# A change to a kernel

A Trainium2 kernel in Tile. Each change is traced through the code before it is run; then its result is given, and at the end why.

## The inputs

From the reference program:

~~~python
kernel_name = 'mk_perceiver_d1_seqx_r4_887c45'
~~~

The reference program's inputs, by name, type and shape:

~~~text
x: float32 [16, 64, 1024]
ctx_1024: float32 [16, 1601, 256]
mask_SxS2_ff0: float32 [64, 1601]
L0_attn_w_gate: float32 [2752, 1024]
L0_attn_w_up: float32 [2752, 1024]
L0_attn_w_down: float32 [1024, 2752]
L0_ffn_router_w: float32 [8, 1024]
L0_ffn_router_b: float32 [8]
L0_ffn_A: float32 [8, 16, 1024]
L0_ffn_Bm: float32 [8, 1024, 16]
~~~

## The kernel

This version passes the check below. Parts that the changes do not touch are left out, as marked.

~~~python
import math
from contextlib import ExitStack
import concourse.bass as bass
import concourse.tile as tile
from concourse import mybir
from concourse.masks import make_identity
from concourse._compat import with_exitstack
F32 = mybir.dt.float32
I32 = mybir.dt.int32
# ... lines 10 to 15 stand in the diff
PSUM = bass.MemoryType.PSUM
P = 128
B, S, D = 16, 64, 1024
T, C = 1601, 256
HD = 32
NT = B * S // P
NTC = (T + P - 1) // P
TL = T - (NTC - 1) * P
PARTS = [(0, 289), (289, 801), (801, 1089), (1089, T)]
NCH = len(PARTS)
I = 2752
IC = 344
NIC = I // IC
NH = D // P
NIB = (I + P - 1) // P
NCC = NIC // 2
NB = NIB // 2
PARTS_D = [(0, 3), (3, 6), (6, 9), (9, NB)]
HC = D // 2
WC = 3 * HC
GW, DW = NCC * (NH // 2) * IC, NB * HC
NU = 16
assert I % 2 == 0
K_ZERO = I // 2
E, R = 8, 16
SCALING = 8.0 / R
EPS = 1e-5
# ... lines 43 to 58 left out
):
    nc = tc.nc
    const = ctx.enter_context(tc.tile_pool(name="const", bufs=1))
    dram = ctx.enter_context(
        tc.tile_pool(name="dram", bufs=1, space=bass.MemoryType.DRAM)
    )
    small = ctx.enter_context(tc.tile_pool(name="small", bufs=4))
    ident = const.tile([P, P], F32, name="ident")
    make_identity(nc, ident)
    neg_half = const.tile([P, 1], F32, name="neg_half")
    nc.gpsimd.memset(neg_half, -0.5)
# ... lines 70 to 79 left out
    class Norm:
        def __init__(self, xt, name):
            self.xt, self.name = xt, name
            self.st = small.tile([P, 2, 6], F32, tag="st", name=f"st_{name}")
        def half(self, j):
            dve.bn_stats(self.st[:, j, :], self.xt[:, j * 512 : (j + 1) * 512])
        def end(self):
            name = self.name
            mv = small.tile([P, 2], F32, tag="mv", name=f"mv_{name}")
            dve.bn_aggr(mv, self.st)
            ve = small.tile([P, 1], F32, tag="ve", name=f"ve_{name}")
            dve.tensor_scalar(ve, mv[:, 1:2], EPS, None, ALU.add)
            rstd = small.tile([P, 1], F32, tag="rstd", name=f"rstd_{name}")
# ... lines 93 to 95 left out
    def new_pool(stack, name, bufs, side="left", space=bass.MemoryType.SB):
        return stack.enter_context(
            tc.tile_pool(name=name, bufs=bufs, side=side, space=space, reuse_waits="tile")
# ... lines 99 to 124 left out
    def sums_in(u):
        (w, _), n = sum_columns(u)
        sums[u] = twp.tile([P, 4, DW // NU], F32, tag="tw", name=f"tw{u}")[:, :, :n]
        pool.dma_start(sums[u], w)
    def sums_made(u):
        b11, b12, b21, b22 = (sums[u][:, j, :] for j in range(4))
        pool.tensor_tensor(b12, b12, b11, ALU.subtract)
        pool.tensor_tensor(b22, b22, b12, ALU.subtract)
        pool.tensor_tensor(b11, b22, b11, ALU.subtract)
        pool.tensor_tensor(b21, b21, b22, ALU.subtract)
    def sums_out(u):
        (_, t), _ = sum_columns(u)
        pool.dma_start(t, sums[u])
# ... lines 138 to 144 left out
    def load_kv(b):
# ... lines 146 to 148 left out
        for h in range(2):
            rows = ctx_t[b, h * P : (h + 1) * P]
# ... lines 151 to 167 left out
    def scaled_rows(i, norm, engine):
        xn = xnp.tile([P, 2, 4, 4, HD], F32, tag="xn", name=f"xn{i}")
# ... lines 170 to 186 left out
    class Group:
# ... lines 188 to 191 left out
        def scores(self, c, spare=False):
# ... lines 193 to 202 left out
            t0, t1 = PARTS[c]
# ... lines 204 to 210 left out
            for g in range(4):
                rows = slice(g * HD, (g + 1) * HD)
# ... lines 213 to 220 left out
        def masked(self, c, heads=range(4)):
            t0, t1 = PARTS[c]
            for g in heads:
                dve.tensor_tensor_reduce(
# ... lines 225 to 227 left out
                    scale=1.0,
# ... lines 229 to 231 left out
                    accum_out=self.mx[:, g, c : c + 1],
# ... lines 233 to 236 left out
        def softmax(self, g):
            act.activation(
                self.sc[g], self.sc[g], AF.Exp, bias=self.nm[:, g : g + 1], scale=1.0,
                accum_out=self.sums[:, g : g + 1],
            )
        def turn(self, heads):
            copies, rest = [], None
# ... lines 244 to 278 left out
        def keep(self):
# ... lines 280 to 293 left out
    def finish_tile(i, h, home=ps_t, tag="pt"):
        if h == 0:
            att[i] = xnp.tile([P, 2, 4, 4, HD], F32, tag="xn", name=f"att{i}")
        rows = att[i][:, h]
        pt = home.tile([P, 4, P], F32, tag=tag, name=f"pto{i}_{h}")
        for r in range(4):
            pe.transpose(
                pt[:, r, :], oT[i][:, h, r].rearrange("p b s -> p (b s)"), ident
            )
        def add():
            pool.tensor_tensor(
                rows, rows, rs_tok[i][:, h].unsqueeze(3).to_broadcast([P, 4, 4, HD]),
                ALU.mult,
            )
            xv = x[i].rearrange("p (h g r d) -> p h r g d", h=2, g=4, r=4)
            pool.tensor_tensor(xv[:, h], xv[:, h], rows, ALU.add)
        return (rows, pt.rearrange("p r (g d) -> p r g d", g=4)), add
# ... lines 311 to 314 left out
    norm = Norm(x[0], "q0")
    for j in range(2):
        norm.half(j)
    norm.end()
    xn = scaled_rows(0, norm, dve)
    warm = ps_t.tile([P, 4, P], F32, tag="pt", name="warm")
    for _ in range(24):
        pe.transpose(warm[:, 0, :], ident, ident)
    for h in range(2):
        turn_queries(0, xn, h)
    for group, c in [(groups[0], c) for c in range(NCH)] + [(groups[1], c) for c in range(2)]:
        group.scores(c, spare=c % 2 == 1)
        if c % 2 == 0:
            for _ in range(4):
                pe.transpose(group.ps[3][:, 3 * P :], ident, ident)
# ... lines 330 to 332 left out
    first, first_xn = (xnp, otp), {}
    for n in range(ng):
# ... lines 335 to 337 left out
        if m == 2 and i < NT:
# ... lines 339 to 341 left out
        if n == ng - 3:
            for j in range(2):
                x[j] = xp.tile([P, D], F32, tag="x", name=f"x{j}_f")
                sp_queue.dma_start(x[j], xs[j])
        for d in range(2):
            add = None
            long = (groups[n + 1], 2 * d + 1) if n + 1 < ng and n + d > 0 else None
            short = (groups[n + 1 + d], 2 - 2 * d) if n + 1 + d < ng else None
            if long:
                long[0].scores(long[1])
            if i < NT and d == 1 and m >= 6:
                turn_queries(i, xn, m - 6)
            if n > 8 and 3 <= 2 * m + d <= 4:
                copy, add = finish_tile(i - 2, 1 - d)
                act.copy(*copy)
            copies = group.turn((2 * d, 2 * d + 1))
            on_act = 3 if last else 5
            for copy in copies[:on_act]:
                act.copy(*copy)
            if long:
                long[0].masked(long[1], (3, 0, 1, 2))
            for copy in copies[on_act:]:
                dve.tensor_copy(*copy)
            if short:
                short[0].scores(short[1])
                short[0].masked(short[1])
            if d == 0:
                for g in (2, 3):
                    group.softmax(g)
            elif n + 1 < ng:
                for g in range(2):
                    groups[n + 1].softmax(g)
            if add:
                add()
            if n > 0:
# ... lines 377 to 387 stand in the diff
                if (m, d) in ((4, 0), (5, 0)):
                    norm.half(m - 4)
# ... lines 390 to 395 stand in the diff
                norm.half(0)
                norm.half(1)
                norm.end()
                dve.tensor_scalar(xn, x[d], norm.mean, norm.rstd, ALU.subtract, ALU.mult)
                first_xn[d] = xn
    early.close()
    ring = new_pool(ffn, "ring", 6)
    hsp = new_pool(ffn, "hS", 2)
    sp = {0: new_pool(ffn, "s0", 2)}
# ... lines 405 to 413 stand in the diff
        xdp = new_pool(ffn, "xd", 1)
        selp = new_pool(ffn, "sel", 1)
        mw = new_pool(ffn, "moe_w", 1)
        mp = new_pool(ffn, "moe", 1)
        rp = new_pool(ffn, "route", 2)
        marks = ps_o.tile([P, 512], F32, tag="po", name="marks").bitcast(I32)
        ra_sb = mw.tile([P, NH, E + E * R], F32, name="ra_sb")
        nc.scalar.dma_start(ra_sb, ra)
        bm_sb = mw.tile([E * R, D], F32, name="bm_sb")
# ... lines 423 to 431 stand in the diff
    A21 = S3
    PRODUCTS = {
        1: (A11, (0, 0)), 2: (A12, (0, 2)), 3: (S4, (0, 3)), 4: (A22, (1, 2)),
        5: (S1, (1, 1)), 6: (S2, (1, 3)), 7: (S3, (1, 0)),
    }
    ORDER = [6, 1, 2, 5, 7, 3, 4]
    def weight_part(k, quarter, c0, c1, name):
        w = ring.tile([P, WC], F32, tag="w", name=name)[:, : c1 - c0]
        summed, q = quarter
# ... lines 441 to 447 stand in the diff
            for j in range(4):
                pe.transpose(pt[:, j, :], src()[:, j * P : (j + 1) * P], ident)
# ... lines 450 to 479 stand in the diff
        for c in range(NCC):
            box = {}
            banks = {p: plan.hold("pg") for p in ORDER}
            held_u, opening = plan.hold("u"), plan.hold("opening")
            def unit(p, c=c, box=box):
                factor, quarter = PRODUCTS[p]
                w = weight_part(
                    k, quarter, c * 4 * IC, (c + 1) * 4 * IC, f"w_{name}_{c}_{p}"
                )
                pg = ps_g.tile([P, HC], F32, tag="pg", name=f"pg_{name}_{c}_{p}")
                box[p] = pg[:, :IC]
                for j in range(NH // 2):
                    pe.matmul(
                        box[p], hS[n][:, factor, j, :], w[:, j * IC : (j + 1) * IC],
                        start=(j == 0), stop=(j == NH // 2 - 1),
                    )
            def home(i, half, c=c):
                return s[i][:, (half * NCC + c) * IC : (half * NCC + c + 1) * IC]
            def summed(dst, q0, q1, box=box, c=c, home=home):
                if dst == "u":
                    box[dst] = tmu.tile([P, HC], F32, tag="u", name=f"u_{name}_{c}")[:, :IC]
                elif dst not in box and not gated:
                    box[dst] = home(*dst)
                elif dst not in box:
                    box[dst] = tmv.tile([P, IC], F32, tag="v", name=f"v_{name}_{c}_{dst}")
                if q1:
                    dve.tensor_tensor(box[dst], box[q0], box[q1], ALU.add)
                else:
                    act.copy(box[dst], box[q0])
            def end(dst, box=box, home=home):
                rows = home(*dst)
                if gated:
                    pool.tensor_tensor(rows, rows, box[dst], ALU.mult)
                else:
                    act.activation(rows, rows, AF.Silu)
            def sum_task(args, deps, frees=(), takes=None, engine="DVE", f=summed):
                return add(
                    engine, 0.44, lambda: f(*args), deps, 0, takes=takes, frees=frees
                )
            def ended(dst, dep, frees=None, c=c, f=end):
                i, half = dst
                done[i][half * NCC + c] = add(
                    "POOL" if gated else "ACT", 0.9 if gated else 0.44, lambda: f(dst),
                    [dep] + (gated or []), 0, frees=frees,
                )
            t = {}
            for j, p in enumerate(ORDER):
                t[p] = add(
                    "PE", 2.32, lambda p=p, f=unit: f(p),
                    first(p) + ([t[ORDER[j - 1]]] if j else []), rank,
                    takes=(banks[p], None if j else opening),
                    frees=(
                        opening if p == 7 else None,
# ... lines 533 to 535 left out
            c11, c12, c21, c22 = (i1, 0), (i1, 1), (i2, 0), (i2, 1)
            held = {q: plan.hold("v") if gated else None for q in (c11, c12, c21, c22)}
# ... lines 538 to 543 left out
                (c21, 7, "u"), [t["12"], t[7]], (banks[7], held_u), held[c21]
            )
            t["22"] = sum_task((c22, 5, c21), [t["21"]], banks[5], held[c22])
            ended(c22, t["22"], held[c22])
            ended(c12, sum_task((c12, 3, c12), [t["12"], t[3]], banks[3]), held[c12])
            ended(
                c21, sum_task((c21, 4, c21), [t["22"], t[4]], banks[4]), held[c21]
            )
        return done
# ... lines 553 to 559 stand in the diff
                if i == i1:
                    hS[n] = hsp.tile([P, 7, NH // 2, P], F32, tag="hS", name=f"hS{n}")
                pool.memset(s[i][:, I:], 0.0)
                if i not in first_xn:
                    nc.sync.dma_start(s[i][:, D : 2 * D], xs[i])
            if i == i1:
                held_h[n] = plan.hold("hS")
            t = add(
                "POOL", 0.1, start, after(i), rank,
                takes=held_h[n] if i == i1 else None,
            )
            if i == i2:
                t.deps.append(began)
# ... lines 573 to 580 stand in the diff
                    quad_turned(
# ... lines 582 to 588 stand in the diff
            return lambda: engine.tensor_tensor(
                *(hS[n][:, q].rearrange("p k t -> p (k t)") for q in (dst, q0, q1)), op
# ... lines 591 to 600 stand in the diff
        box = {}
        def magnitudes():
            for j, i in enumerate(pair):
                a[j] = selp.tile([P, I], F32, tag=f"a{j}", name=f"a{i}")
                rank = selp.tile([P, I], I16, tag=f"rank{j}", name=f"rank{n}_{j}")
                box[f"rank{j}"], box[f"keep{j}"] = rank, rank.bitcast(BF16)
                dve.tensor_scalar(
                    a[j].bitcast(I32), s[i][:, :I].bitcast(I32), 0x7FFFFFFF, None,
# ... lines 609 to 615 stand in the diff
            box["over"] = small.tile([P, 2], F32, tag="over", name=f"over{n}")
        t = add("DVE", 3.4, magnitudes, gated[pair[0]] + gated[pair[1]] + after, 1)
        upped = up([t])
        for bit in range(30, -1, -1):
            def below():
                dve.tensor_scalar(
                    box["junk0"], a[0], box["cand"][:, 0:1].bitcast(F32),
                    float(-K_ZERO), ALU.is_lt, ALU.add,
                    accum_out=box["over"][:, 0:1],
# ... lines 625 to 631 stand in the diff
                gone = marks[:, 2 * bit : 2 * bit + 2]
                dve.tensor_scalar(
                    gone, box["over"], 0.0, float(1 << bit), ALU.is_ge, ALU.mult
                )
                cand = small.tile([P, 2], I32, tag="cand", name=f"cand{n}_{bit}")
                dve.scalar_tensor_tensor(
                    cand, box["cand"], (1 << bit) >> 1, gone,
                    ALU.bitwise_or, ALU.bitwise_xor,
                )
                box["cand"] = cand
                box["over"] = small.tile([P, 2], F32, tag="over", name=f"over{n}_{bit}")
# ... lines 643 to 688 stand in the diff
                    rows, keep = (
                        q[:, :I].rearrange("p (h c) -> p h c", h=2)[
                            :, :, c * IC : (c + 1) * IC
                        ]
                        for q in (s[i], box[f"keep{j}"])
                    )
                    pool.tensor_tensor(rows, rows, keep, ALU.mult)
                deps = [t, upped[i][c], upped[i][NCC + c]]
                kept[i].append(add("POOL", 1.8, zero, deps, 0))
            marked[j] = kept[i]
            kept[i] = kept[i] * 2
        return kept, t
    def turned(pair, rank, upped):
        done = {i: [] for i in pair}
        for q in range(0, NIB, 4):
            n = min(4, NIB - q)
            chunks = range(q * P // IC, min(NIC - 1, ((q + n) * P - 1) // IC) + 1)
            for i in pair:
                box, px = {}, plan.hold("px")
                def turn(q=q, n=n, i=i, box=box):
                    pt = px_tile([P, 4, P], f"ptd_{i}_{q}")
                    for c in range(q, q + n):
                        pe.transpose(
                            pt[:, c - q, :], s[i][:, c * P : (c + 1) * P], ident
                        )
                    box["pt"] = pt
                def copy(q=q, n=n, i=i, box=box):
                    act.copy(
                        s[i][:, q * P : (q + n) * P],
                        box["pt"][:, :n, :].rearrange("p c t -> p (c t)"),
                    )
                t = add(
                    "PE", 0.12 * n + 0.1, turn, [upped[i][c] for c in chunks], rank, takes=px
                )
                done[i] += [add("ACT", 0.52, copy, [t], 0, frees=px)] * n
        return done
    def down(pair, n, rank, turns):
# ... lines 726 to 731 stand in the diff
            if quarter == S1:
                return box["S1"][:, b0 * P : b1 * P]
            i, half = {
                A11: (i1, 0), S2: (i1, 0), A12: (i1, 1), S4: (i1, 1), S3: (i2, 0),
                A22: (i2, 1),
            }[quarter]
            return s[i][:, (half * NB + b0) * P : (half * NB + b1) * P]
        def turned(i, half, j):
            b0, b1 = PARTS_D[j]
            return turns[i][half * NB + b0 : half * NB + b1]
        def summed(j, dst, q0, q1, op):
            if dst == S1 and "S1" not in box:
                box["S1"] = sump.tile([P, NB * P], F32, tag="S1", name=f"S1_{n}")
            pool.tensor_tensor(rows(dst, j), rows(q0, j), rows(q1, j), op)
        def unit(p, j):
            quarter, weight = PRODUCTS[p]
            b0, b1 = PARTS_D[j]
            if j == 0:
                box[p] = ps_g.tile([P, HC], F32, tag="pg", name=f"pd_{n}_{p}")
            if p == 1 and j == 0:
                for i in pair:
                    x[i] = xdp.tile([P, D], F32, tag=f"x{i % 2}", name=f"xd{i}")
                    nc.sync.dma_start(x[i], xs[i])
            w = weight_part(2, weight, b0 * HC, b1 * HC, f"w_d{n}_{p}_{j}")
            for b in range(b0, b1):
                pe.matmul(
                    box[p], rows(quarter, j)[:, (b - b0) * P : (b - b0 + 1) * P],
                    w[:, (b - b0) * HC : (b - b0 + 1) * HC],
                    start=(b == 0), stop=(b == NB - 1),
                )
        def task(engine, cost, f, args, deps, rank=0, **kw):
# ... lines 763 to 769 stand in the diff
            box["u"] = tmu.tile([P, HC], F32, tag="u", name=f"u_d{n}")
            act.copy(box["u"], box[1])
        def end_u():
            dve.tensor_tensor(box["u"], box[6], box["u"], ALU.add)
        def to_x(i, half, what, engine):
            xo = x[i][:, half * HC : (half + 1) * HC]
            engine.tensor_tensor(xo, box[what], xo, ALU.add)
        sums = {
            5: sum_tasks(
                S1, A21, A22, ALU.add, lambda j: turned(i2, 0, j) + turned(i2, 1, j)
            )
        }
        sums[7] = sum_tasks(
            S3, A11, A21, ALU.subtract, lambda j: [sums[5][j]] + turned(i1, 0, j)
        )
        t, parts = {}, []
        def product(p, ready):
            t[p] = []
            for j, (b0, b1) in enumerate(PARTS_D):
                deps = ready(j) + parts[-1:]
                t[p].append(
# ... lines 791 to 797 stand in the diff
        product(1, lambda j: turned(i1, 0, j))
        sums[6] = sum_tasks(
            S2, S1, A11, ALU.subtract, lambda j: [t[1][j], sums[5][j], sums[7][j]]
        )
        product(5, lambda j: [sums[5][j]])
        product(7, lambda j: [sums[7][j]])
        product(6, lambda j: [sums[6][j]])
        product(2, lambda j: turned(i1, 1, j))
        sums[3] = sum_tasks(
            S4, A12, S2, ALU.subtract, lambda j: [t[2][j], t[6][j], sums[6][j]]
        )
        product(3, lambda j: [sums[3][j]])
        product(4, lambda j: turned(i2, 1, j))
        rows_of = {11: (i1, 0), 12: (i1, 1), 21: (i2, 0), 22: (i2, 1)}
        ends = {}
        def added(q, what, frees=(), engine="DVE"):
            deps = ([ends[q]] if q in ends else []) + t[what][-1:]
            ends[q] = task(
                engine, 0.6 if engine == "DVE" else 1.25, to_x,
                (*rows_of[q], what, dve if engine == "DVE" else pool), deps, frees=frees,
            )
        added(11, 1)
        added(12, 5)
        added(22, 5, banks[5])
        added(22, 7)
        added(21, 7, banks[7])
        t["p1"] = task("ACT", 0.52, start_u, (), t[1] + [ends[11]], frees=banks[1], takes=held_u)
        t["u"] = [task("DVE", 0.6, end_u, (), t[6] + [t["p1"]], frees=banks[6])]
        for q in (12, 21, 22):
            added(q, "u", held_u if q == 22 else (), "POOL")
# ... lines 828 to 834 stand in the diff
            return rp.tile([P, width], F32, tag=name, name=f"{name}_{i}")
        def first_largest(v, nm, name):
            eq, n, one = row(f"eq{name}"), row(f"n{name}"), row(f"one{name}")
            dve.tensor_scalar(eq, v, nm, 0.0, ALU.add, ALU.is_equal)
            dve.tensor_tensor_scan(n, eq, eq, 0.0, ALU.add, ALU.max)
# ... lines 840 to 846 stand in the diff
                pe.matmul(
                    pl, h3T()[:, k, :], ra_sb[:, k, :],
                    start=(k == 0), stop=(k == NH - 1),
                )
# ... lines 851 to 857 stand in the diff
            p = row("p")
            act.activation(p, box["lg"], AF.Exp, bias=box["nm"], scale=1.0)
            box["p"] = p
        def choose():
            lg, nm = box["lg"], box["nm"]
            one1 = first_largest(lg, nm, "1")
            rest, m2, sel = row("rest"), row("m2", 1), row("sel")
            dve.scalar_tensor_tensor(rest, one1, LOWEST, lg, ALU.mult, ALU.add)
            dve.tensor_reduce(m2, rest, AX.X, ALU.max, negate=True)
            one2 = first_largest(rest, m2, "2")
            dve.tensor_tensor(sel, one1, one2, ALU.add)
            box["sel"] = sel
# ... lines 870 to 911 stand in the diff
        done = []
        for j in range(2):
            cols = slice(j * 512, (j + 1) * 512)
            py = plan.hold("px")
            def back(j=j, cols=cols):
                py = px_tile([P, 512], f"py{i}_{j}")
                pe.matmul(py, box["hwT"], bm_sb[:, cols], start=True, stop=True)
                box["py", j] = py
            def result(j=j, cols=cols):
                dve.scalar_tensor_tensor(
                    s[i][:, cols], box["py", j], box["norm"], x[i][:, cols],
                    ALU.mult, ALU.add,
                )
                nc.sync.dma_start(out[i * P : (i + 1) * P, cols], s[i][:, cols])
            tb = add("PE", 0.9, back, [t], 0, takes=py)
            done.append(add("DVE", 0.7, result, [tb], 0, frees=py))
        return done
    pairs = [(i, i + 1) for i in range(0, NT, 2)]
    order = ["g0", "u0", "g1", "d0", "u1", "g2", "g3", "d1", "u2", "d2", "u3", "d3"]
    rank = {name: 10 + 10 * j for j, name in enumerate(order)}
    gated = [gate(pairs[0], 0, rank["g0"], lambda i: [])]
    t = add("PE", 2.9, lambda: groups[-1].values(0, NTC), [], rank["g0"] - 5)
    t = add("ACT", 0.3, lambda: groups[-1].keep(), [t], 0)
    def end():
        for h in range(2):
            copy, add = finish_tile(NT - 1, h, ps_x, "px")
            act.copy(*copy)
            add()
        nc.sync.dma_start(xs[NT - 1], x[NT - 1])
# ... lines 941 to 946 stand in the diff
            pair, n, gated[n], chosen,
            lambda t: widen(1, n, pair, rank[f"u{n}"], f"u{n}", lambda p: t, t),
        )
        chosen = [t]
        turns = turned(pair, rank[f"d{n}"] - 1, kept)
        downed = down(pair, n, rank[f"d{n}"], turns)
        for i in pair:
            ends[i] = experts(i, downed[i])
        if n == 0:
            gated.append(
                gate(pairs[3], 3, rank["g3"], lambda i: ends[i - 6])
            )
    plan.run()
class Plan:
# ... lines 961 to 963 left out
    class Task:
        def __init__(self, engine, cost, emit, deps, rank, takes, margin):
            self.engine, self.cost, self.emit = engine, cost, emit
            self.deps, self.rank, self.takes, self.margin = list(deps), rank, takes, margin
            self.end = None
    def __init__(self, buffers):
        self.buffers, self.tasks = buffers, []
        self.hold = self.Hold
    def add(self, engine, cost, emit, deps, rank, takes=None, frees=None, margin=0.0):
        holds, frees = (
            [hold for hold in (h if isinstance(h, tuple) else (h,)) if hold]
            for h in (takes, frees)
        )
        task = self.Task(engine, cost, emit, deps, rank, holds, margin)
        for hold in frees:
            hold.freed_by = task
        self.tasks.append(task)
        return task
    def run(self):
        hop = 0.1
        waiting = {e: [] for e in ("PE", "DVE", "ACT", "POOL")}
        for n, task in enumerate(self.tasks):
            task.key = (task.rank, n)
            waiting[task.engine].append(task)
        for tasks in waiting.values():
            tasks.sort(key=lambda task: task.key)
# ... lines 990 to 992 left out
        def done(task, engine):
            hops = hop * (task.engine != engine)
            return task.end is not None and task.end + hops <= now + 1e-9
        def free_of(hold):
            held, count = taken[hold.kind], self.buffers[hold.kind]
            return len(held) < count or done(held[-count].freed_by, "")
        while left:
            started = False
            for engine, tasks in waiting.items():
                if free[engine] > now:
                    continue
                for task in tasks:
                    if not all(done(d, engine) for d in task.deps):
                        continue
                    if task.margin and any(d.end + task.margin > now for d in task.deps):
                        continue
                    if not all(free_of(hold) for hold in task.takes):
                        continue
                    for hold in task.takes:
                        taken[hold.kind].append(hold)
                    task.emit()
                    task.end = free[engine] = now + task.cost
                    tasks.remove(task)
# ... lines 1016 to 1032 left out
):
# ... lines 1034 to 1059 left out
    for name, a in laid_out.items():
# ... lines 1061 to 1063 left out
        args.append(nc.dram_tensor(f"in_{name}_dram", a.shape, dt, kind="ExternalInput").ap())
    args.append(nc.dram_tensor("out_0_dram", (B * S, D), F32, kind="ExternalOutput").ap())
# ... lines 1066 to 1069 left out
~~~

## The check

Each version is built for the chip and then run in the instruction-level simulator with its race detector on. The run must end, and the outputs must be finite and agree with the reference within bounds. A version can fail by a data race, a semaphore race, a deadlock, NaN or inf, wrong values, a read of memory that it has not written, or a refusal by the build. The simulator fills memory that was never written with NaN and refuses most reads of bytes that still belong to an earlier tile. Tile gives a tile its slot at its first write; tiles of one tag take their slots in the order in which the code first writes them, while other ready work may be reordered; a deadlock over slots is found when the kernel is built.

## Change 1, to the kernel above

~~~diff
--- before.py
+++ after.py
@@ -10,6 +10,7 @@
 BF16 = mybir.dt.bfloat16
 I16 = mybir.dt.int16
 U8 = mybir.dt.uint8
+I8 = mybir.dt.int8
 AF = mybir.ActivationFunctionType
 ALU = mybir.AluOpType
 AX = mybir.AxisListType
@@ -377,11 +378,6 @@
                 groups[n - 1].values(*((0, NTC // 2), (NTC // 2, NTC))[d])
                 if d == 1:
                     groups[n - 1].keep()
-            if d == 1 and 0 <= n - 3 < 3 * NU:
-                sums_made(n - 3)
-                sums_out(n - 3)
-            if d == 1 and 0 <= n - 2 < 3 * NU:
-                sums_in(n - 2)
             if i < NT:
                 if (m, d) == (4, 0):
                     norm = Norm(x[i], f"q{i}")
@@ -390,6 +386,11 @@
                 if (m, d) == (5, 1):
                     norm.end()
                     xn = scaled_rows(i, norm, pool)
+            if d == 1 and 0 <= n - 3 < 3 * NU:
+                sums_made(n - 3)
+                sums_out(n - 3)
+            if d == 1 and 0 <= n - 2 < 3 * NU:
+                sums_in(n - 2)
             if last:
                 xn = first[d].tile([P, D], F32, tag=("xn", "oT")[d], name=f"xn_f{d}")
                 norm = Norm(x[d], f"f{d}")
@@ -405,9 +406,9 @@
     ps_g = new_pool(ffn, "ps_g", 5, "left", PSUM)
     ps_x = new_pool(ffn, "ps_x", 2, "right", PSUM)
     tmu, tmv = new_pool(ffn, "tmu", 2), new_pool(ffn, "tmv", 3)
-    selp = mp = rp = sump = xdp = ra_sb = bm_sb = rb_sb = marks = None
+    selp = mp = rp = sump = xdp = ra_sb = bm_sb = rb_sb = ra_sums = marks = None
     def attention_over():
-        nonlocal selp, mp, rp, sump, xdp, ra_sb, bm_sb, rb_sb, marks
+        nonlocal selp, mp, rp, sump, xdp, ra_sb, bm_sb, rb_sb, ra_sums, marks
         late.close()
         sp[1] = new_pool(ffn, "s1", 4)
         sump = new_pool(ffn, "S1", 1)
@@ -423,9 +424,10 @@
         nc.scalar.dma_start(bm_sb, bm)
         rb_sb = mw.tile([P, E], F32, name="rb_sb")
         nc.scalar.dma_start(rb_sb, router_b.to_broadcast([P, E]))
+        ra_sums = mw.tile([P, E + E * R], F32, name="ra_sums")
     def px_tile(shape, name):
         return ps_x.tile(shape, F32, tag="px", name=name)
-    plan = Plan({"pg": 5, "px": 2, "u": 2, "v": 3, "hS": 2, "opening": 1})
+    plan = Plan({"pg": 5, "px": 2, "u": 2, "v": 3, "hS": 2, "opening": 1, "S1": 1})
     add = plan.add
     s, hS, held_h, hs, a, marked = {}, {}, {}, {}, {}, {0: [], 1: []}
     A11, A12, A22, S1, S2, S3, S4 = range(7)
@@ -441,7 +443,7 @@
         home = ts[k] if summed else (wg, wu, wd)[k]
         nc.sync.dma_start(w, home[q, :, c0:c1])
         return w
-    def quad_turned(src, dst, rank, name, after):
+    def quad_turned(src, dst, rank, name, after, takes=None):
         box, px = {}, plan.hold("px")
         def turn():
             pt = px_tile([P, 4, P], f"pt_{name}")
@@ -450,30 +452,51 @@
             box["pt"] = pt
         def copy():
             act.copy(dst(), box["pt"])
-        t = add("PE", 0.55, turn, after, rank, takes=px)
+        t = add("PE", 0.55, turn, after, rank, takes=(px, takes))
         return add("ACT", 0.55, copy, [t], 0, frees=px)
+    def measured(rows, junk, rank, name, after, margin=0.0, on_dve=False):
+        box = {}
+        def one(tag):
+            box[tag] = small.tile([P, 1], F32, tag=tag, name=f"{tag}_{name}")
+            return box[tag]
+        def stats(j):
+            if j == 0:
+                box["st"] = small.tile([P, 2, 6], F32, tag="st", name=f"st_{name}")
+            dve.bn_stats(box["st"][:, j, :], rows()[:, j * 512 : (j + 1) * 512])
+            if j == 1:
+                mv = small.tile([P, 2], F32, tag="mv", name=f"mv_{name}")
+                dve.bn_aggr(mv, box["st"])
+                dve.tensor_scalar(one("ve"), mv[:, 1:2], EPS, None, ALU.add)
+                dve.tensor_scalar(one("minus"), mv[:, 0:1], -1.0, None, ALU.mult)
+        def mean():
+            act.activation(
+                junk(), rows(), AF.Copy, scale=-1.0 / D, accum_out=one("minus")
+            )
+        def squares():
+            act.activation(
+                junk(), rows(), AF.Square, bias=box["minus"], scale=1.0,
+                accum_out=one("sq"),
+            )
+        def power():
+            if not on_dve:
+                pool.tensor_scalar(one("ve"), box["sq"], 1.0 / D, EPS, ALU.mult, ALU.add)
+            pool.tensor_tensor(one("rstd"), box["ve"], neg_half, ALU.pow)
+        if on_dve:
+            t = add("DVE", 0.7, lambda: stats(0), after[:1], rank, margin=margin)
+            t = add("DVE", 1.25, lambda: stats(1), after[1:] + [t], rank, margin=margin)
+            return box, add("POOL", 0.6, power, [t], rank)
+        t = add("ACT", 1.25, mean, after, rank, margin=margin)
+        t = add("ACT", 1.25, squares, [t], rank)
+        return box, add("POOL", 0.9, power, [t], rank)
     def normed(rows, xn, rank, name, after, margin=0.0):
-        box = {}
-        def stats():
-            st = small.tile([P, 2, 6], F32, tag="st", name=f"st_{name}")
-            for j in range(2):
-                dve.bn_stats(st[:, j, :], rows()[:, j * 512 : (j + 1) * 512])
-            mv = small.tile([P, 2], F32, tag="mv", name=f"mv_{name}")
-            dve.bn_aggr(mv, st)
-            ve = small.tile([P, 1], F32, tag="ve", name=f"ve_{name}")
-            dve.tensor_scalar(ve, mv[:, 1:2], EPS, None, ALU.add)
-            box.update(mv=mv, ve=ve)
-        def power():
-            rstd = small.tile([P, 1], F32, tag="rstd", name=f"rstd_{name}")
-            pool.tensor_tensor(rstd, box["ve"], neg_half, ALU.pow)
-            box["rstd"] = rstd
+        box, t = measured(rows, xn, rank, name, after, margin)
+        def shift():
+            box["shift"] = small.tile([P, 1], F32, tag="shift", name=f"shift_{name}")
+            pool.tensor_tensor(box["shift"], box["minus"], box["rstd"], ALU.mult)
         def scale():
-            dve.tensor_scalar(
-                xn(), rows(), box["mv"][:, 0:1], box["rstd"], ALU.subtract, ALU.mult
-            )
-        t = add("DVE", 1.75, stats, after, rank, margin=margin)
-        t = add("POOL", 0.6, power, [t], rank)
-        return add("DVE", 0.85, scale, [t], rank)
+            act.activation(xn(), rows(), AF.Identity, bias=box["shift"], scale=box["rstd"])
+        t = add("POOL", 0.3, shift, [t], rank)
+        return add("ACT", 1.1, scale, [t], rank)
     def widen(k, n, pair, rank, name, first, gated):
         i1, i2 = pair
         done = {i: [None] * NIC for i in pair}
@@ -553,7 +576,7 @@
     def gate(pair, n, rank, after):
         i1, i2 = pair
         engine, name, cost = (dve, "DVE", 0.62) if n == 0 else (pool, "POOL", 1.25)
-        turned = []
+        turned, ahead = [], 5 if n else rank
         for i in pair:
             def start(i=i):
                 s[i] = sp[i % 6 > 1].tile([P, NIB * P], F32, tag="s", name=f"s{i}")
@@ -573,8 +596,8 @@
             began = t
             if i not in first_xn:
                 t = normed(
-                    lambda i=i: s[i][:, D : 2 * D], lambda i=i: s[i][:, :D], min(rank, 2),
-                    f"f{i}", [t], 3.0,
+                    lambda i=i: s[i][:, D : 2 * D], lambda i=i: s[i][:, :D], ahead,
+                    f"f{i}", [t], 15.0,
                 )
             for half, q in enumerate((A11, A12) if i == i1 else (A21, A22)):
                 turned.append(
@@ -582,7 +605,7 @@
                         lambda i=i, half=half: first_xn.get(i, s[i])[
                             :, half * HC : (half + 1) * HC
                         ],
-                        lambda q=q: hS[n][:, q], rank, f"f{i}_{half}", [t],
+                        lambda q=q: hS[n][:, q], ahead, f"f{i}_{half}", [t],
                     )
                 )
         def summed(dst, q0, q1, op):
@@ -591,10 +614,10 @@
             )
         hs[n] = turned
         t11, t12, t21, t22 = turned
-        t1 = add(name, cost, summed(S1, A21, A22, ALU.add), [t21, t22], rank)
-        t2 = add(name, cost, summed(S2, S1, A11, ALU.subtract), [t1, t11], rank)
-        t3 = add(name, cost, summed(S3, A11, A21, ALU.subtract), [t1, t11], rank)
-        t4 = add(name, cost, summed(S4, A12, S2, ALU.subtract), [t2, t12], rank)
+        t1 = add(name, cost, summed(S1, A21, A22, ALU.add), [t21, t22], ahead)
+        t2 = add(name, cost, summed(S2, S1, A11, ALU.subtract), [t1, t11], ahead)
+        t3 = add(name, cost, summed(S3, A11, A21, ALU.subtract), [t1, t11], ahead)
+        t4 = add(name, cost, summed(S4, A12, S2, ALU.subtract), [t2, t12], ahead)
         ready = {1: t11, 2: t12, 3: t4, 4: t22, 5: t1, 6: t2, 7: t3}
         return widen(0, n, pair, rank, f"g{n}", lambda p: [ready[p]] + (p == 6) * [t1, t3], None)
     def drop_small(pair, n, gated, after, up):
@@ -609,7 +632,8 @@
                     ALU.bitwise_and,
                 )
             box["junk0"] = selp.tile([P, I], U8, tag="junk0", name=f"junk{n}")
-            box["junk1"] = selp.tile([P, I], U8, tag="junk1", name=f"junk1_{n}")
+            for j in range(2):
+                box[f"sign{j}"] = selp.tile([P, I], I8, tag=f"sign{j}", name=f"sign{n}_{j}")
             cand = small.tile([P, 2], I32, tag="cand", name=f"cand{n}")
             dve.memset(cand, 1 << 30)
             box["cand"] = cand
@@ -625,7 +649,7 @@
                 )
             def signs():
                 act.activation(
-                    box["junk1"], a[1], AF.Sign, bias=box["cand"][:, 1:2].bitcast(F32),
+                    box["sign1"], a[1], AF.Sign, bias=box["cand"][:, 1:2].bitcast(F32),
                     scale=-1.0, accum_out=box["over"][:, 1:2],
                 )
             def settle(bit=bit):
@@ -643,46 +667,51 @@
             t0 = add("DVE", 3.15, below, [t], 3)
             t1 = add("ACT", 2.8, signs, [t], 3)
             t = add("DVE", 0.35, settle, [t0, t1], 1)
+        def sign_sums(j, what):
+            box[what] = small.tile([P, 1], F32, tag=what, name=f"{what}{n}")
+            act.activation(
+                box[f"sign{j}"], a[j], AF.Sign, bias=box["cand"][:, j : j + 1].bitcast(F32),
+                scale=-1.0, accum_out=box[what],
+            )
+        def square_sums():
+            box["unequal"] = small.tile([P, 1], F32, tag="unequal", name=f"unequal{n}")
+            act.activation(
+                box["sign1"], box["sign1"], AF.Square, accum_out=box["unequal"]
+            )
         def one_short():
-            short = small.tile([P, 1], F32, tag="short", name=f"short{n}")
             thr1 = box["cand"][:, 1:2]
+            step = small.tile([P, 1], I32, tag="step", name=f"step{n}")
             dve.tensor_scalar(
-                box["junk1"], a[1], thr1.bitcast(F32), float(-K_ZERO), ALU.is_le,
-                ALU.add, accum_out=short,
-            )
-            step = small.tile([P, 1], I32, tag="step", name=f"step{n}")
-            dve.tensor_scalar(step, short, 0.0, None, ALU.is_lt)
+                step, box["unequal"], box["trial"], float(2 * (I - K_ZERO)),
+                ALU.subtract, ALU.is_gt,
+            )
             dve.tensor_tensor(thr1, thr1, step, ALU.add)
-        t = add("DVE", 3.5, one_short, [t], 2)
+        tb = add("ACT", 2.8, lambda: sign_sums(1, "trial"), [t], 2)
+        tb = add("ACT", 2.8, square_sums, [tb], 2)
+        ts1 = add("DVE", 0.4, one_short, [tb], 1)
+        tb = [
+            add("ACT", 2.8, lambda: sign_sums(0, "bal0"), [t], 2),
+            add("ACT", 2.8, lambda: sign_sums(1, "bal1"), [ts1], 2),
+        ]
         kept = {}
         for j, i in enumerate(pair):
-            def balance(j=j):
-                b = small.tile([P, 1], F32, tag="bal", name=f"bal{n}_{j}")
-                act.activation(
-                    box["junk1"], a[j], AF.Sign, bias=box["cand"][:, j : j + 1].bitcast(F32),
-                    scale=-1.0, accum_out=b,
-                )
-                box[f"bal{j}"] = b
             def ranks(j=j):
                 thr = box["cand"][:, j : j + 1].bitcast(F32)
-                eq = box["junk0"]
-                dve.tensor_scalar(eq, a[j], thr, None, ALU.is_equal)
-                dve.tensor_tensor_scan(box[f"rank{j}"], eq, eq, 0.0, ALU.add, ALU.max)
+                dve.tensor_scalar(box["junk0"], a[j], thr, None, ALU.is_equal)
+                dve.tensor_tensor_scan(
+                    box[f"rank{j}"], box["junk0"], box["junk0"], 0.0, ALU.add, ALU.max
+                )
             def keep(j=j):
-                rank, eq = box[f"rank{j}"], box["junk0"]
-                thr = box["cand"][:, j : j + 1].bitcast(F32)
+                rank = box[f"rank{j}"]
                 ties = small.tile([P, 1], F32, tag="ties", name=f"ties{n}_{j}")
                 dve.tensor_scalar(
                     ties, rank[:, I - 1 : I], box[f"bal{j}"], 0.5, ALU.subtract, ALU.mult
                 )
-                dve.scalar_tensor_tensor(eq, rank, ties, eq, ALU.is_gt, ALU.mult)
                 dve.scalar_tensor_tensor(
-                    box[f"keep{j}"], a[j], thr, eq, ALU.is_gt, ALU.add
-                )
-            if j == 0:
-                tb = [add("ACT", 2.8, lambda j=j, f=balance: f(j), [t], 2) for j in range(2)]
-            t = add("DVE", 7.6, ranks, [t] + tb[j:] + marked[j], 2)
-            t = add("DVE", 6.4, keep, [t, tb[j]], 2)
+                    box[f"keep{j}"], rank, ties, box[f"sign{j}"], ALU.is_gt, ALU.is_gt
+                )
+            t = add("DVE", 8.0, ranks, [t] + [ts1] * j + marked[j], 2)
+            t = add("DVE", 3.4, keep, [t, tb[j]], 2)
             kept[i] = []
             for c in range(NCC):
                 def zero(c=c, i=i, j=j):
@@ -726,6 +755,7 @@
         i1, i2 = pair
         box = {}
         banks = {p: plan.hold("pg") for p in PRODUCTS}
+        held_s = plan.hold("S1")
         held_u, opening = plan.hold("u"), plan.hold("opening")
         def rows(quarter, j):
             b0, b1 = PARTS_D[j]
@@ -763,7 +793,10 @@
             return add(engine, cost, lambda: f(*args), deps, rank, **kw)
         def sum_tasks(dst, q0, q1, op, deps):
             return [
-                task("POOL", 1.0, summed, (j, dst, q0, q1, op), deps(j), rank)
+                task(
+                    "POOL", 1.0, summed, (j, dst, q0, q1, op), deps(j), rank,
+                    takes=held_s if (dst, j) == (S1, 0) else None,
+                )
                 for j in range(len(PARTS_D))
             ]
         def start_u():
@@ -791,7 +824,7 @@
                     task(
                         "PE", 0.865 * (b1 - b0), unit, (p, j), deps, rank,
                         takes=() if j else (banks[p], opening if p == 1 else None),
-                        frees=opening if (p, j) == (6, 0) else None,
+                        frees={(6, 0): opening, (6, len(PARTS_D) - 1): held_s}.get((p, j)),
                     )
                 )
                 parts.append(t[p][-1])
@@ -828,7 +861,7 @@
         added(11, 2, banks[2])
         added(12, 3, banks[3])
         added(21, 4, banks[4])
-        return {i1: [ends[11], ends[12]], i2: [ends[22], ends[21]]}
+        return {i1: [ends[11], ends[12]], i2: [ends[21], ends[22]]}
     def experts(i, after):
         box = {}
         def row(name, width=E):
@@ -840,7 +873,10 @@
             dve.scalar_tensor_tensor(one, n, 1.0, eq, ALU.is_equal, ALU.mult)
             return one
         def h3T():
-            return s[i][:, D : 2 * D].rearrange("p (c t) -> p c t", c=NH)
+            if "xT" not in box:
+                xT = sump.tile([P, NB * P], F32, tag="S1", name=f"xT{i}")
+                box["xT"] = xT[:, :D].rearrange("p (c t) -> p c t", c=NH)
+            return box["xT"]
         def logits():
             pl = px_tile([P, E + E * R], f"pl{i}")
             for k in range(NH):
@@ -851,7 +887,14 @@
             box["pl"] = pl
         def biased():
             lg, nm = row("lg"), row("nm", 1)
-            dve.tensor_tensor(lg, box["pl"][:, :E], rb_sb, ALU.add)
+            adj = mp.tile([P, E + E * R], F32, tag="hw", name=f"adj{i}")
+            dve.scalar_tensor_tensor(
+                adj, ra_sums, norm["minus"], box["pl"], ALU.mult, ALU.add
+            )
+            dve.scalar_tensor_tensor(
+                lg, adj[:, :E], norm["rstd"], rb_sb, ALU.mult, ALU.add
+            )
+            box["adj"] = adj
             dve.tensor_reduce(nm, lg, AX.X, ALU.max, negate=True)
             box.update(lg=lg, nm=nm)
         def exponentials():
@@ -870,42 +913,46 @@
         def weigh():
             wt = row("wt")
             dve.tensor_tensor(wt, box["p"], box["sel"], ALU.mult)
-            hw = mp.tile([P, E, R], F32, tag="hw", name=f"hw{i}")
+            hw = box["adj"][:, E:].rearrange("p (e r) -> p e r", e=E)
             dve.tensor_tensor(
                 hw,
-                box["pl"][:, E:].rearrange("p (e r) -> p e r", e=E),
+                hw,
                 wt.unsqueeze(2).to_broadcast([P, E, R]),
                 ALU.mult,
             )
-            box.update(hw=hw, wt=wt)
+            box["wt"] = wt
         def normaliser():
-            den, rden, norm = row("den", 1), row("rden", 1), row("norm", 1)
+            den, rden, factor = row("den", 1), row("rden", 1), row("norm", 1)
             dve.tensor_reduce(den, box["wt"], AX.X, ALU.add)
             dve.reciprocal(rden, den)
-            dve.tensor_scalar(norm, rden, SCALING, None, ALU.mult)
-            box["norm"] = norm
+            dve.tensor_scalar(factor, rden, SCALING, norm["rstd"], ALU.mult, ALU.mult)
+            box["norm"] = factor
         def turn():
             ph = px_tile([P, P], f"ph{i}")
-            pe.transpose(ph, box["hw"].rearrange("p e r -> p (e r)"), ident)
+            pe.transpose(ph, box["adj"][:, E:], ident)
             box["ph"] = ph
         def copy():
             hwT = mp.tile([E * R, P], F32, tag="hwT", name=f"hwT{i}")
             act.copy(hwT, box["ph"])
             box["hwT"] = hwT
-        t = normed(lambda: x[i], lambda: s[i][:, :D], 1, f"m{i}", after)
+        norm, t = measured(
+            lambda: x[i], lambda: s[i][:, :D], 1, f"m{i}", after, on_dve=i >= NT - 2
+        )
         copies, pl, ph = [], plan.hold("px"), plan.hold("px")
-        for g in range(2):
+        xT, first = plan.hold("S1"), i % 2
+        for g in (first, 1 - first):
             copies.append(
                 quad_turned(
-                    lambda g=g: s[i][:, g * HC : (g + 1) * HC],
-                    lambda g=g: h3T()[:, 4 * g : 4 * g + 4, :], 0, f"m{i}_{g}", [t],
-                )
-            )
-        tl = add("PE", 2.1, logits, copies, 0, takes=pl)
-        tb = add("DVE", 0.4, biased, [tl], 1)
+                    lambda g=g: x[i][:, g * HC : (g + 1) * HC],
+                    lambda g=g: h3T()[:, 4 * g : 4 * g + 4, :], 0, f"m{i}_{g}",
+                    after[g : g + 1], xT if g == first else None,
+                )
+            )
+        tl = add("PE", 2.1, logits, copies, 0, takes=pl, frees=xT)
+        tb = add("DVE", 0.75, biased, [tl, t, summed_ra], 1, frees=pl)
         te = add("ACT", 0.6, exponentials, [tb], 0)
         t = add("DVE", 2.1, choose, [tb], 1)
-        t = add("DVE", 0.5, weigh, [te, t], 1, frees=pl)
+        t = add("DVE", 0.5, weigh, [te, t], 1)
         add("DVE", 0.6, normaliser, [t], 1)
         t = add("PE", 0.2, turn, [t], 0, takes=ph)
         t = add("ACT", 0.3, copy, [t], 0, frees=ph)
@@ -941,6 +988,19 @@
         attention_over()
     over = add("PE", 1.1, end, [t] + hs[0], rank["g0"] - 5)
     gated += [gate(pairs[n], n, rank[f"g{n}"], lambda i: [over]) for n in (1, 2)]
+    box_ra, held_ra = {}, plan.hold("px")
+    def sum_blocks():
+        dve.tensor_reduce(ra_sums, ra_sb.rearrange("p k e -> p e k"), AX.X, ALU.add)
+    def sum_rows():
+        ones = mp.tile([P, P], F32, tag="hwT", name="ones")
+        pool.memset(ones, 1.0)
+        box_ra["px"] = px_tile([P, E + E * R], "px_ra")
+        pe.matmul(box_ra["px"], ones, ra_sums, start=True, stop=True)
+    t = add("DVE", 1.3, sum_blocks, [over], rank["g1"], margin=30.0)
+    t = add("PE", 0.25, sum_rows, [t], rank["g0"], takes=held_ra)
+    summed_ra = add(
+        "ACT", 0.3, lambda: act.copy(ra_sums, box_ra["px"]), [t], rank["g0"], frees=held_ra
+    )
     ends, chosen = {}, []
     for n, pair in enumerate(pairs):
         kept, t = drop_small(
~~~

### Trace

**1. The hunks in order.**
- `I8` is added as a dtype.
- The `sums_*` block moves below the `Norm` calls of the same trip.
- `ra_sums` [P,136] F32 joins pool `mw`; the plan gains kind "S1" with count 1.
- `quad_turned` gains `takes`.
- `measured` is new (small tags minus, sq, ve, rstd, and on the DVE path st and mv); `normed` moves to ACT, with tag shift.
- `gate` uses rank `ahead` and margin 15.
- `drop_small`: `sign0` and `sign1` are I8 tiles and replace `junk1`; `one_short` and `keep` are rewritten.
- `down` takes and frees hold S1, and its second returned list is reordered.
- `experts`: raw x is transposed into `xT` (pool `sump`, tag "S1"), the mean correction goes into `adj` (tag "hw"), and `rstd` is folded in later.
- `sum_blocks`, `sum_rows` and a copy form `ra_sums`.

**2. Moved sums.** The moved `sums_*` calls touch `tw` tiles and DRAM only. `scaled_rows` touches `xn`. Both use POOL and share no tile, so only issue order changes.

**3. Norm on ACT.** `scale=-1.0 / D, accum_out=one("minus")` gives -mean. `Square` with bias minus gives the sum of (x-mean)². POOL forms sq/D+EPS, then the power -0.5. `shift` = minus·rstd, and `Identity` with scale rstd gives (x-mean)·rstd. The junk is `s[i][:, :D]` and the rows are `s[i][:, D : 2 * D]`: columns 0-1023 and 1024-2047 of 2816, disjoint. ACT takes [P,1] scale and bias operands, as the Trainium skill's ScalarE page states. Each statistic is written ahead of its reader, in an earlier task or in the same one.

**4. Small tags have 4 slots. Can a fifth `minus` precede a reader of the first?** Gate 1 yields f2 and f3, both read soon after. Around d0 the live ones are m0, m1 and possibly f4, f5, which makes four. f6 and f7 need `ends[i - 6]`, the results of experts 0 and 1. The count holds.

**5. Threshold.** For row 1, trial = L-G. `Square` over sign1 in {-1,0,1} gives unequal = L+G. The test `unequal - trial > 2(I-K)` is 2G > 2752, so I-G < K: the old condition count(a<=thr) < 1376. `square_sums` spoils sign1, but `bal1` rewrites it after `ts1`, and `keep` waits on `tb[1]`.

**6. Keep mask.** The new form is (rank>ties) > sign(thr-a). For a>thr the sign is -1, so the result is 1. For a==thr it is rank>ties. For a<thr the sign is 1, so the result is 0. This is the old mask. Output `keep{j}` aliases input `rank{j}` at the same 2-byte elements, one element to one. `junk0` is overwritten by the second `ranks`, but `keep` no longer reads it. The accumulators are F32 while the elementwise output is int8, so -1, 0 and 1 are exact.

**7. Router algebra.** `sum_blocks` reduces k, and ones.T @ ra_sums adds the partitions, so every row holds the column sum over D. adj = raw - mean·sum. Logits = adj·rstd + rb. The hidden part omits rstd, and `factor` = SCALING/den·rstd restores it. The product is linear, so the values agree. `biased` depends on `summed_ra`, and `sum_rows` frees "hwT" before any expert needs it. The matmul has start and stop set, 136 fp32 columns, one bank.

**8. Half-wise dependencies.** i2 now returns `[ends[21], ends[22]]`, halves 0 and 1. `after[g : g + 1]` therefore matches `x[i][:, g * HC : ...]`. For i1 the list is 11, 12, also halves 0, 1. On the DVE path `after[:1]` and `after[1:]` fit bn_stats j=0 and j=1.

**9. Is S1 free when xT takes it?** S1 readers are product 5, `sums[6]` and `sums[7]`'s dependency chain; products are chained through `parts`, and 6 follows 5 and 7. The hold is freed by (6,3), the last part of 6. That is late enough.

**10. Only the first half takes the xT hold; can the second half run without it?** The ends arrive in order 22 (POOL, soon after product 6), 11 (product 2), 12 (product 3), 21 (product 4). Expert i2 with first=1 takes S1 on ends[22] and keeps it until its logits, after ends[21]. Expert i1's g=0 is refused. Its g=1 needs only ends[12] and px, so its turn and copy are emitted, and `h3T()` creates xT for i1 while xT of i2 is live in the single slot. The plan's guard is bypassed.

**11. Does that close a cycle?** The copy i1/g1 waits for the release of xT i2. That release needs turn i2/g0, copy i2/g0 and logits i2, all later in the code. None reads xT i1. The stuck copy keeps one px slot; the other carries pt i2/g0 and then pl i2. Turn i1/g0 is emitted only after logits i2, because its hold waits on `tl`. Ready work may be reordered past the stuck copy, so ACT can issue copy i2/g0, and first-write order on "S1" stays xT i2, then xT i1. The next down's S1 sum is emitted far later, behind a whole u phase of 28 units of 2.32 us. This stalls rather than locks, if the reordering reaches far enough.

**12. `adj` has one slot, live from `biased` to `turn`.** If `biased` of i1 were emitted before `turn` of i2, it would wait. `turn` of i2 needs `weigh` on DVE and a px slot. pl i1 holds one px and the other remains. Again no cycle is seen.

**13. Space in bytes, late phase.** ring 36864, hS 28672, s 67584, tmu 4096, tmv 4128, S1 5632, xd 8192, a 22016, rank 11008, junk0 2752, signs 5504, mw 9024, adj+hwT 1056, ident 512: total 207040. rp with 16 one-line tags of two 32-byte slots adds 1024, and the printed small tags about 2050, making roughly 210110 of about 212800. The unprinted small tiles decide the rest. The change adds about 4 KB: 2752 + 544 + 32 + small tags. It fits on the printed lines, with about 2,700 bytes left.

**14. Operand legality.** `adj` reads one PSUM input (`pl`) and SBUF `ra_sums`. POOL touches only SBUF. `tensor_scalar` with an immediate and a pointer is allowed. `xT[:, :D]` is 1024 of 1408 columns.

**15. Weighing.** The arithmetic and value paths hold. The riskiest new access is the ungated first write of xT for i1. It is ordered by the slot release and untangled by the second px slot and by `frees=xT` on the logits task. Residual risks are a slot deadlock there and tight SBUF. The forecast is a pass.

Verdict before the run: it passes the check (chance of passing: 66 in 100).

### Result

The version deadlocked.

~~~text
DeadlockException: Deadlock detected!
Tile s6_16180 (needed by I-16183, InstDMACopy from kernel.py::587) is waiting for a slot of tag 's' of pool 's0' (bufs=2); all of that tag's slots are held by s0_14003, s1_14006.
Tile xd2_16425 (needed by I-16426, InstDMACopy from kernel.py::784) is waiting for a slot of tag 'x0' of pool 'xd' (bufs=1); all of that tag's slots are held by xd0_15327.
Tile xd3_16427 (needed by I-16428, InstDMACopy from kernel.py::784) is waiting for a slot of tag 'x1' of pool 'xd' (bufs=1); all of that tag's slots are held by xd1_15329.
Tile xT0_15674 (needed by I-15675, InstTensorCopy from kernel.py::77) is waiting for a slot of tag 'S1' of pool 'S1' (bufs=1); all of that tag's slots are held by xT1_15606.
Tile w_u1_1_6_15895 (needed by I-15896, InstDMACopy from kernel.py::444) is waiting for a slot of tag 'w' of pool 'ring' (bufs=6); all of that tag's slots are held by w_u1_0_1_15718, w_u1_0_2_15746, w_u1_0_3_15842, w_u1_0_4_15865, w_u1_0_5_15785, w_u1_0_7_15809.
If the tiles on a line above must be live at the same time, raise bufs= for their tag or give some of them another tag.
  line 1126, in kernel: with tile.TileContext(nc) as tc:
~~~

## Trying a fix

Step 10 found it: `xT0_15674` waits for tag `S1`, bufs=1, held by `xT1_15606`, because expert 0's second half bypasses the hold. Step 11's escape by reordering evidently failed. Step 12's unguarded single `adj` slot is the same slip, so both need plan ordering.

~~~diff
--- before.py
+++ after.py
@@ -428,5 +428,7 @@
     def px_tile(shape, name):
         return ps_x.tile(shape, F32, tag="px", name=name)
-    plan = Plan({"pg": 5, "px": 2, "u": 2, "v": 3, "hS": 2, "opening": 1, "S1": 1})
+    plan = Plan({
+        "pg": 5, "px": 2, "u": 2, "v": 3, "hS": 2, "opening": 1, "S1": 1, "adj": 1,
+    })
     add = plan.add
     s, hS, held_h, hs, a, marked = {}, {}, {}, {}, {}, {0: [], 1: []}
@@ -941,4 +943,5 @@
         copies, pl, ph = [], plan.hold("px"), plan.hold("px")
         xT, first = plan.hold("S1"), i % 2
+        held_adj = plan.hold("adj")
         for g in (first, 1 - first):
             copies.append(
@@ -946,14 +949,16 @@
                     lambda g=g: x[i][:, g * HC : (g + 1) * HC],
                     lambda g=g: h3T()[:, 4 * g : 4 * g + 4, :], 0, f"m{i}_{g}",
-                    after[g : g + 1], xT if g == first else None,
+                    after[g : g + 1] + copies, xT if g == first else None,
                 )
             )
         tl = add("PE", 2.1, logits, copies, 0, takes=pl, frees=xT)
-        tb = add("DVE", 0.75, biased, [tl, t, summed_ra], 1, frees=pl)
+        tb = add(
+            "DVE", 0.75, biased, [tl, t, summed_ra], 1, takes=held_adj, frees=pl
+        )
         te = add("ACT", 0.6, exponentials, [tb], 0)
         t = add("DVE", 2.1, choose, [tb], 1)
         t = add("DVE", 0.5, weigh, [te, t], 1)
         add("DVE", 0.6, normaliser, [t], 1)
-        t = add("PE", 0.2, turn, [t], 0, takes=ph)
+        t = add("PE", 0.2, turn, [t], 0, takes=ph, frees=held_adj)
         t = add("ACT", 0.3, copy, [t], 0, frees=ph)
         done = []
~~~

The second half now waits for the first half's copy, whose turn holds S1, so `xT0` is first written only after `logits` of expert 1. `biased` likewise waits until the other expert's `turn` has read `adj`. No bytes are added. A waiting `pl` may keep one px slot longer, but the other remains for `ph`. The open risks are a second slot cycle hidden by this one, and values or space on left-out lines. Chance of passing: 77 in 100.

The patched version passed the check.

The run confirms that the patched version builds and passes, though it was not run on a chip. It cures the fault by giving `S1` the order it needs. The `adj` hold was never run alone, so its need is unproven. The tag `hwT`, also one slot, has no hold; no run shows it failing.

## Why change 1 failed

A one-slot tile is safe from such a wait if its first write is emitted after the last use of the tile that holds the slot. The plan's hold gives that order only if every task that can create the tile takes the hold or follows the task that does. The check's description supplies the rest: Tile gives the slot at first write, in code order, so a tile emitted too early waits for releases emitted after it. The message shows `xT1` holding the slot that `xT0` needs; it does not show where expert 1's remaining copy and logits were held up. Before the change `h3T()` returned columns of the expert's own `s[i]`, so the transposed rows needed no slot of their own, and `hw` was created in `weigh`, on which `turn` depends directly.

On a chip. The build stops while the instructions are being ordered, so no program exists and nothing reaches a chip.

The trace in hindsight. Step 10 had the fault in hand: "The plan's guard is bypassed." Step 11 then dismissed it with "Ready work may be reordered past the stuck copy". That other work may be reordered does not promise that ACT and PE reach expert 1's remaining copy and logits. Step 11 itself hedged with "if the reordering reaches far enough", yet step 15 called the access "untangled".

Step 12 has the same weakness: "Again no cycle is seen" did not establish an order for the single `hw` slot. The message does not name that tag, and the patched version closes it with a hold, so whether it would fail alone was not run. The sums in step 13 recount correctly to 207040.

To carry over. When a change puts a lazily created tile in a tag whose few slots are guarded by a scheduler's hold, check that every task able to create it first takes the hold, depends on the one that does, or is ordered in some other way after the last use of the tile whose slot it needs. Do not close a wait on later-emitted work by assuming that reordering will reach it.
